# A change to a kernel

A Trainium2 kernel in Tile. Each change is traced through the code before it is run; then its result is given, and at the end why.

## The inputs

From the reference program:

~~~python
kernel_name = 'mk_adj_preln_d4_adj_128_3893f7'
~~~

The reference program's inputs, by name, type and shape:

~~~text
x: float32 [2708, 128]
adj: float32 [2708, 2708]
L1_gnn_msg_w: float32 [128, 256]
L1_gnn_msg_b: float32 [128]
L1_gnn_upd_w: float32 [128, 256]
L1_gnn_upd_b: float32 [128]
L1_gnn_ln_w: float32 [128]
L1_gnn_ln_b: float32 [128]
L2_gnn_W_msg: float32 [128, 128]
L2_gnn_b_msg: float32 [128]
L2_gnn_W_ih: float32 [384, 128]
L2_gnn_W_hh: float32 [384, 128]
L2_gnn_b_ih: float32 [384]
L2_gnn_b_hh: float32 [384]
L3_gnn_ff0_w: float32 [2, 128, 128]
L3_gnn_ff1_w: float32 [2, 128, 128]
L3_gnn_attn_w: float32 [2, 256]
L3_gnn_g1: float32 [128]
L3_gnn_b1: float32 [128]
L3_gnn_g2: float32 [128]
L3_gnn_b2: float32 [128]
~~~

## The kernel

This version passes the check below. Parts that the changes do not touch are left out, as marked.

~~~python
from contextlib import ExitStack
import concourse.bass as bass
import concourse.tile as tile
from concourse import mybir
from concourse._compat import with_exitstack
from concourse.masks import make_identity
F32 = mybir.dt.float32
BF16 = mybir.dt.bfloat16
AF = mybir.ActivationFunctionType
ALU = mybir.AluOpType
AX = mybir.AxisListType
U16 = mybir.dt.uint16
# ... lines 13 to 16 left out
N = 2708
D = 128
NT = (N + P - 1) // P
# ... lines 20 to 31 left out
GROUPS = [(t, min(4, NT - t)) for t in range(0, NT, 4)]
# ... lines 33 to 38 left out
def listed_layers(ctx: ExitStack, tc: tile.TileContext, x, adj, w, out, flag):
# ... lines 40 to 99 left out
    def turn(dst, p, rows, k, first=0, copy=None):
        for q in range(k):
            m = size(first + q)
            nc.tensor.transpose(p[:, q * P : q * P + m], rows(q)[0:m, :], ident[0:m, 0:m])
# ... lines 104 to 125 left out
    before = keep.tile([P, P], BF16, name="before")
# ... lines 127 to 155 left out
    def turn_rows(g):
        t, k = GROUPS[g]
        c, n = span(t, k)
        turn(hT[:, c : c + n], bank("p_h1"), lambda q: h[:, t + q, :], k, t, nc.scalar.copy)
    def blocks_of(g):
        return 4 * g, min(4, NB - 4 * g)
    def destinations(g):
# ... lines 163 to 176 left out
    def split_destinations(g):
# ... lines 178 to 218 left out
    sump = l0.enter_context(tc.tile_pool(name="l0p", bufs=4, space=PSUM))
# ... lines 220 to 222 left out
    LAST = len(GROUPS) - 1
# ... lines 224 to 227 left out
    def load_cut(c, s):
        g0, gk = GROUPS[s]
        lo, hi = window(c)
        if c < LAST:
# ... lines 232 to 243 left out
    def mask_near(c, s):
# ... lines 245 to 247 left out
        for n in range(g0, g0 + gk):
            m = size(n)
            for b in near_blocks(n):
# ... lines 251 to 254 left out
                p = lastp if c == LAST else marked
                v = nears[n, b] = p.tile([P, JB], F32, name=f"near{n}_{b}" if c == LAST else "near")
# ... lines 257 to 261 left out
    def list_cut(c, s, n):
        m = size(n)
        lo = window(c)[0]
        units = []
        for b in range(4 * c, min(4 * c + 4, NB)):
            if b in near_blocks(n):
                units.append((b, nears.pop((n, b))[0:m, 0 : width(b)]))
            elif n < LATER:
                units.insert(0, (b, cuts[c, s][0:m, n - GROUPS[s][0], b * JB - lo : b * JB - lo + width(b)]))
        for k in range(0, len(units), 2):
            for b, v in units[k : k + 2]:
                nc.vector.max(val[0:m, n, b, :], v)
            for b, v in units[k : k + 2]:
                nc.vector.max_index(col[0:m, n, b, :], val[0:m, n, b, :], v)
# ... lines 276 to 287 left out
                sump.tile([P, CH], F32, name="sums")[:, 0 : 2 * (D + 1)].rearrange("p (q d) -> p q d", q=2)
# ... lines 289 to 297 left out
                )
        todo = list(range(g0, g0 + gk))
        js = list(range(t0, t0 + tk))
        turns = [js[q : q + 2] for q in range(0, tk, 2)] if gk < 4 == tk else [[j] for j in js]
        for js in turns:
            p = turnp.tile([P, CH], F32, name="p_T")
            k, n = size(js[0]), len(js)
            for i, j in enumerate(js):
                for q in range(gk):
                    m, e = size(g0 + q), j * P - lo
                    nc.tensor.transpose(
                        p[0:k, i * iw + q * P : i * iw + q * P + m], a[0:m, q, e : e + k], ident[0:m, 0:m]
                    )
            aT = turned.tile([P, CH], F32, name="aT")
            nc.scalar.copy(aT[0:k, 0 : n * iw], p[0:k, 0 : n * iw])
            write_one()
            written.append((
                adjT[0:k, js[0] : js[0] + n, i0 : i0 + iw], aT[0:k, 0 : n * iw].rearrange("p (j i) -> p j i", j=n)
            ))
            if c > 0 and todo and gk == 4:
                products(todo.pop(0))
        for n in todo:
            products(n)
        if c == s:
            for q in range(gk):
                m = size(g0 + q)
                e = (g0 + q) * P - lo
                dg = marked.tile([P, P], F32, name="dg", bufs=2)
                nc.gpsimd.tensor_tensor(dg[0:m, 0:m], a[0:m, q, e : e + m], ident[0:m, 0:m], ALU.mult)
                nc.scalar.activation(
                    dg[0:m, 0:m], dg[0:m, 0:m], AF.Copy, accum_out=own[0:m, g0 + q : g0 + q + 1]
                )
    def invert(g):
        t, k = GROUPS[g]
        r = inv[:, t : t + k]
        for b in range(0, k, 2):
            sums = last_sums if g == LAST else accs[g][b // 2]
            nc.vector.reciprocal(r[:, b : b + 2], sums[:, :, D])
        nc.vector.tensor_scalar(lim[:, 0:k], r, FMAX, None, ALU.min)
        nc.vector.scalar_tensor_tensor(r, r, FMAX, lim[:, 0:k], op0=ALU.is_le, op1=ALU.mult)
    def sums_of(g, q):
        return (last_sums if g == LAST else accs[g][q // 2])[:, q % 2, 0:D]
    def spread(g):
        t, k = GROUPS[g]
        part_x = pool.tile([P, 4, D], F32, bufs=1, name="part_x")
        for q in range(k):
            nc.scalar.activation(part_x[:, q, :], sums_of(g, q), AF.Identity, scale=inv[:, t + q : t + q + 1])
        nc.gpsimd.tensor_tensor(xs[:, t : t + k, :], xs[:, t : t + k, :], part_x[:, 0:k, :], ALU.add)
    def enter(g):
        t, k = GROUPS[g]
        invert(g)
        for q in range(k):
            m = size(t + q)
            nc.vector.scalar_tensor_tensor(
                xs[0:m, t + q, :], sums_of(g, q)[0:m, :], inv[0:m, t + q : t + q + 1], xs[0:m, t + q, :],
                op0=ALU.mult, op1=ALU.add,
            )
        state["m", g] = moments(tiles_of(xs, t, k), "n1")
    def rows(g):
        t, k = GROUPS[g]
        scale_rows(tiles_of(h, t, k), tiles_of(xs, t, k), *factors(*state.pop(("m", g))), AF.Relu)
    ordered.enter_context(tc.manual_schedule())
    load_cut(0, 0)
    load_rest()
    for s in range(1, RING):
        load_cut(0, s)
    nc.vector.tensor_scalar(offdiag, ident, -1.0, 1.0, ALU.mult, ALU.add)
    nc.gpsimd.memset(last_sums, 1.0)
    nc.gpsimd.memset(h0[:, :, D], 1.0)
    state["m", -1] = moments(tiles_of(xs, 0, 4), "n0")
    for q in range(2):
        nc.gpsimd.memset(wheres[q], 0.0)
    order = [(c, s) for c in range(LAST) for s in range(len(GROUPS))]
    mask_near(0, 0)
    for i, (c, s) in enumerate(order):
        g0, gk = GROUPS[s]
        list_cut(c, s, g0)
        if i == 0:
            scale_rows(
                [h0[:, q, 0:D] for q in range(4)], tiles_of(xs, 0, 4), *factors(*state.pop(("m", -1))), AF.Relu
# ... lines 378 to 384 stand in the diff
        if i > 0 and i - 1 + RING < len(order):
            load_cut(*order[i - 1 + RING])
        if c == LAST - 2:
            load_cut(LAST, s)
        if i == 0:
            sum_rows(*GROUPS[1])
        work_cut(c, s)
        if c == 0:
            for stage, g in (
                ((sum_rows, 2), (sum_squares, 1), (sum_rows, 3), (sum_squares, 2), (normal_rows, 1)),
                ((sum_rows, 4), (sum_squares, 3), (normal_rows, 2)),
                ((sum_rows, 5), (sum_squares, 4), (normal_rows, 3)),
                ((sum_squares, 5), (normal_rows, 4)),
                ((normal_rows, 5),),
# ... lines 399 to 417 stand in the diff
        if (c, s) == (0, 3):
            nc.sync.dma_start(msg_wT, w["msg_wT"])
            nc.sync.dma_start(upd_wT, w["upd_wT"])
            for v, name in ((upd_b, "upd_b"), (ln_w, "ln_w"), (ln_b, "ln_b"), (msg_b, "msg_b")):
                nc.sync.dma_start(v, w[name].partition_broadcast(P))
        if (c, s) == (2, 3):
            W_msgT, W_ihT, W_hhT = load(late, "W_msgT"), load(late, "W_ihT"), load(late, "W_hhT")
            b_msg, b_ih, b_hh = load_columns(late, "b_msg"), load_columns(late, "b_ih"), load_columns(late, "b_hh")
            ff0T, ff0, ff1T = load(late, "ff0T"), load(late, "ff0"), load(late, "ff1T")
            attn = load_columns(late, "attn")
# ... lines 428 to 434 stand in the diff
    for q, k in ((0, P), (1, TAIL)):
        nc.scalar.copy(last_sums[0:k, q, :], accs[LAST][0][0:k, q, :])
    for s in range(len(GROUPS)):
        mask_near(LAST, s)
    l0.close()
    gate_b = late.tile([P, 2], F32, name="gate_b")
    half_b = late.tile([P, 1], F32, name="half_b")
    NX = 2 * D + 4
    w_x = late.tile([P, NX], F32, name="w_x")
    def late_weights():
        nc.vector.tensor_tensor(gate_b, b_ih[:, 0:2], b_hh[:, 0:2], ALU.add)
        nc.vector.tensor_scalar(gate_b, gate_b, 0.5, None, ALU.mult)
        nc.vector.tensor_scalar(half_b, b_hh[:, 2:3], 0.5, None, ALU.mult)
        nc.vector.tensor_copy(w_x[:, 0 : 2 * D], ff0T)
        for k in range(2):
            p = bank("p_w")[:, 0:2]
            nc.tensor.matmul(p, ff0[:, k, :], attn[:, 2 * k : 2 * k + 2], start=True, stop=True)
            nc.vector.tensor_copy(w_x[:, 2 * D + k : 2 * D + k + 1], p[:, 1:2])
            nc.vector.tensor_copy(w_x[:, 2 * D + 2 + k : 2 * D + 3 + k], p[:, 0:1])
    with (
        tc.tile_pool(name="l1i", bufs=2, reuse_waits="tile") as work,
        tc.tile_pool(name="l1w", bufs=1, reuse_waits="tile") as once,
        tc.tile_pool(name="l1s", bufs=4, reuse_waits="tile") as selpool,
        tc.tile_pool(name="l1b", bufs=3, reuse_waits="tile") as three,
        tc.tile_pool(name="l1y", bufs=2, space=PSUM, reuse_waits="tile") as ypool,
        tc.tile_pool(name="l1m", bufs=2, space=PSUM, reuse_waits="tile") as mpool,
        tc.tile_pool(name="l1p", bufs=1, space=PSUM, reuse_waits="tile") as acc,
        tc.tile_pool(name="l1r", bufs=1, space=PSUM, reuse_waits="tile") as rpool,
    ):
        def split(dst, src, rest):
            nc.scalar.copy(dst[0], src)
            nc.vector.tensor_tensor(rest, src, dst[0], ALU.subtract)
            nc.scalar.copy(dst[1], rest)
            nc.gpsimd.tensor_tensor(dst[2], rest, dst[1], ALU.subtract)
        def count_rows(t):
            some = work.tile([P, NB, S], BF16, name="some")
            nc.vector.tensor_scalar(some, val[:, t, :, :], 0.0, None, ALU.is_gt)
            with nc.allow_low_precision("counts up to 8"):
                nc.vector.reduce_sum(rows_n[:, t, :], some, AX.X)
        def compare(dst, numbers, op):
            n = numbers.shape[1]
            nc.vector.tensor_tensor(
                dst.rearrange("p b (x r) -> p b x r", r=R),
                count_h.rearrange("p (x r) -> p x r", r=R).unsqueeze(1).to_broadcast([P, n, P // R, R]),
                numbers.unsqueeze(2).to_broadcast([P, n, P // R, R]),
                op,
            )
        def load_late(t):
            units = late_blocks[(t - 1) * AT_ONCE : t * AT_ONCE] if t > 0 else []
            if not units:
                return
            cols = work.tile([P, WIDE, JB], F32, name="cols_a")
            state["late", t] = []
            for i, (n, b) in enumerate(units):
                m, k = size(n), width(b)
                nc.sync.dma_start(cols[0:m, i, 0:k], adj[n * P : n * P + m, b * JB : b * JB + k])
                state["late", t].append((n, b, cols[0:m, i, 0:k]))
        def list_late(t):
            units = state.pop(("late", t), [])
            for n, b, a in units:
                nc.vector.max(val[0 : size(n), n, b, :], a)
            for n, b, a in units:
                nc.vector.max_index(col[0 : size(n), n, b, :], val[0 : size(n), n, b, :], a)
        WIDE_AT = (len(late_blocks) + AT_ONCE - 1) // AT_ONCE + 1
        pieces = [(b, min(WIDE, NB - 1 - b)) for b in range(0, NB - 1, WIDE)]
        def load_wide():
            cols = state["wide"] = work.tile([P, WIDE, JB], F32, name="cols_a")
            for i, (b, k) in enumerate(pieces):
                nc.sync.dma_start(
                    cols[i * TAIL : (i + 1) * TAIL, 0:k, :],
                    adj[FULL * P : N, b * JB : (b + k) * JB].rearrange("r (b e) -> r b e", e=JB),
                )
        def list_wide():
            cols = state.pop("wide")
            tops = once.tile([P, WIDE, S], F32, name="tops")
            tops_at = once.tile([P, WIDE, S], U16, name="tops_at")
            rows_of = [TAIL * sum(k > q for b, k in pieces) for q in range(WIDE)]
            for q, m in enumerate(rows_of):
                nc.vector.max(tops[0:m, q, :], cols[0:m, q, :])
            for q, m in enumerate(rows_of):
# ... lines 515 to 520 left out
        def rank(t):
# ... lines 522 to 525 left out
        def describe(t):
# ... lines 527 to 531 left out
        def select_rows(t):
# ... lines 533 to 544 left out
                st["line"] = work.tile([P, HP], F32, name="line")
# ... lines 546 to 558 left out
            slot = work.tile([P, NB], F32, name="slot")
# ... lines 560 to 611 left out
        def columns(t):
# ... lines 613 to 707 left out
        def update(g, step):
# ... lines 709 to 723 left out
            rows = tiles_of(u, 0, k)
            if step == 1:
                nc.scalar.activation(u[:, 0:k, :], u[:, 0:k, :], AF.Gelu)
            if step == 2:
                nc.vector.tensor_tensor(u[:, 0:k, :], u[:, 0:k, :], h[:, t : t + k, :], ALU.add)
                ups[g].append(moments(rows, "n1u"))
            if step in (3, 6):
                ups[g].append(factors(*ups[g].pop()))
            if step == 4:
                scale_rows(rows, rows, *ups[g].pop(), AF.Identity)
                for v, op in ((ln_w, ALU.mult), (ln_b, ALU.add)):
                    nc.gpsimd.tensor_tensor(u[:, 0:k, :], u[:, 0:k, :], v.unsqueeze(1).to_broadcast([P, k, D]), op)
            if step == 5:
                nc.vector.tensor_tensor(xs[:, t : t + k, :], xs[:, t : t + k, :], u[:, 0:k, :], ALU.add)
                ups[g].append(moments(tiles_of(xs, t, k), "n2"))
            if step == 7:
                scale_rows(tiles_of(h, t, k), tiles_of(xs, t, k), *ups[g].pop(), AF.Relu)
                ups.pop(g)
        def updates(t):
            for g, (first, k) in enumerate(GROUPS):
                step = t - (first + k + 1)
                if 0 <= step < STEPS:
                    update(g, step)
        GB = (NB + 3) // 4
        def period(t, between=()):
            now, c, b, a = (0 <= t + q < NT for q in range(4))
            last = 0 <= t - 1 < NT
            if c and not between:
                put_values(t + 1)
            for k in range(GB):
                for step in between[k : k + 1]:
                    step()
                if now:
                    combine(t, k)
                if k == 0 and c:
                    pass_on(t + 1)
                if k == 1 and a:
                    rank(t + 3)
                if k == 1 and last:
                    gather(t - 1, GB - 2)
                elif k in (3, 5) and now:
                    gather(t, k - 3)
                if now:
                    activate(t, k)
                if k == 1 and last:
                    gather(t - 1, GB - 1)
                    close_tile(t - 1)
                elif k in (3, 5) and now:
                    gather(t, k - 2)
                if k == 1:
                    if now and t % 2 == 0 and t + 2 < NT:
                        project(t // 2 + 1)
                    for g, (first, n) in enumerate(GROUPS):
                        if t == first + n + 1:
                            mix(g)
                if k in (1, 2) and b:
                    fetch(t + 2, k - 1)
                if k == 1 and a:
                    describe(t + 3)
                if k == 2:
                    if now and t % 2 == 0 and t + 2 < NT:
                        sources(t // 2 + 1)
                    if a:
                        select_rows(t + 3)
                    if now and t + 4 < NT:
                        count_rows(t + 4)
                    updates(t)
                if k > 0 and c:
                    put_more(t + 1, k)
                if k == 3 and c:
                    columns(t + 1)
                if k == 3 and b:
                    place(t + 2)
                if k == 4 and a:
                    finish_rows(t + 3)
                if k == 4:
                    load_late(t + 1)
                    if t + 1 == WIDE_AT:
                        load_wide()
                if k == GB - 1:
                    list_late(t)
                    if t == WIDE_AT:
                        list_wide()
        def fetch_both(t):
            for half in range(2):
                fetch(t, half)
# ... lines 810 to 817 stand in the diff
                nc.vector.reduce_sum(rows_n[:, 1:4, :], some4, AX.X)
        def close_lists(_):
# ... lines 820 to 832 stand in the diff
        putpool = puts.enter_context(tc.tile_pool(name="l1q", bufs=2, reuse_waits="tile"))
        for step, n in ((put_values, 0), (put_rest, 0), (finish_rows, 2)):
            step(n)
        if True:
            period(0)
            for t in range(1, NT + 1):
                period(t)
            for t in range(NT + 1, NT + 1 + STEPS):
                updates(t)
        ordered.close()
        puts.close()
        over = fix.tile([P, 2], F32, name="over1")
        many = once.tile([P, NT, NB], BF16, tag="picked", name="many")
        nc.vector.tensor_tensor(many, ends, rows_n, ALU.add)
        nc.vector.tensor_scalar(many, many, float(E), None, ALU.is_gt)
        nc.vector.reduce_sum(over[:, 0:1], many, AX.XY)
        nc.vector.tensor_scalar(many, val[:, :, :, S - 1], 0.0, None, ALU.is_gt)
        nc.vector.reduce_sum(over[:, 1:2], many, AX.XY)
        nc.vector.tensor_tensor(flag, over[:, 0:1], over[:, 1:2], ALU.add)
    lists.close()
    l3 = ctx.enter_context(tc.tile_pool(name="l3", bufs=1))
    h3 = l3.tile([P, NT, D], F32, name="h3")
    mask = l3.tile([P, NT, N], U8, name="mask")
    hv = l3.tile([P, NT, 2, D + 1], F32, name="hv")
    lift = l3.tile([P, NT, 2], F32, name="lift")
    row = l3.tile([P, 2, N], F32, name="row")
    score = l3.tile([P, NT, 4], F32, name="score")
    nc.gpsimd.memset(score[:, NT - 1, :], 0.0)
    nc.gpsimd.memset(hv[:, NT - 1, :, :], 0.0)
    nc.gpsimd.memset(lift[:, NT - 1, :], 0.0)
    nc.gpsimd.memset(mask[:, NT - 1, :], 0)
    ident_8 = l3.tile([P, P], U8, name="ident_8")
    nc.vector.tensor_copy(ident_8, ident)
    PIECE = 5
    below = l3.tile([P, 3 * len(GROUPS) * ((NT + PIECE - 1) // PIECE)], F32, name="below")
    nc.gpsimd.memset(below, 0.0)
    looked = []
    RUNS = ((0, 3), (3, 8), (11, 8), (19, 3))
    MOST = 8
    accs = ctx.enter_context(tc.tile_pool(name="l23p", bufs=1, space=PSUM))
    clock = [0.0]
    following = []
    def follow(steps):
        following.append([steps, clock[0]])
    def spend(units):
        clock[0] += units
    def advance():
        for f in list(following):
            while f[1] <= clock[0]:
                wait = next(f[0], None)
                if wait is None:
                    following.remove(f)
                    break
                f[1] = clock[0] + wait
    ready = set()
    padded = []
    def weigh(run, unit, pool):
        c, n = span(*run)
        j, k = divmod(unit, 2)
        wt = pool.tile([P, n], F32, name="wt") if n == run[1] * P else padded[unit % len(padded)]
        nc.vector.scalar_tensor_tensor(
            wt[:, 0:n], row[:, k, c : c + n], lift[:, j, k : k + 1], mask[:, j, c : c + n],
            op0=ALU.max, op1=ALU.mult,
        )
        return wt
    def products(run, numbers, pool, ahead, before=None):
        banks = None
        wts = []
        units = 2 * NT
        touched = set()
        for u in range(units + ahead):
            if u < units:
                while u // 2 not in ready:
                    spend(0.5)
                    advance()
                wts.append(weigh(run, u, pool))
            v = u - ahead
            if v < 0:
                continue
            if v == 0:
# ... lines 913 to 935 left out
        sums = [banks[s // 3][:, s % 3, :] for s in range(2 * rn)]
# ... lines 937 to 945 left out
    def evacuate(run, banks):
# ... lines 947 to 953 left out
        while s < 2 * rn:
# ... lines 955 to 958 left out
            elif s + k - 1 in tails:
# ... lines 960 to 965 left out
    def close(run, sums, first):
# ... lines 967 to 980 left out
        rows = tiles_of(att, 0, n)
        mv = moments(rows, "n4")
        yield 4.5
        scale_rows(rows, rows, *factors(*mv), AF.Identity)
# ... lines 985 to 1019 left out
    def close_run(run, sums, apart=9):
# ... lines 1021 to 1200 left out
def dense_layers(ctx: ExitStack, tc: tile.TileContext, x, adj, w, out):
# ... lines 1202 to 1243 left out
    def layer_norm(dst, src, groups, relu=False, gain=None, shift=None):
        with tc.tile_pool(name="ln", bufs=1) as pool:
# ... lines 1246 to 1264 left out
            elif gain is None:
# ... lines 1266 to 1270 left out
    def rows_to_T(dst, rows):
        for t0 in range(0, NT, 4):
            p = bank("p_rT")
            ts_ = range(t0, min(t0 + 4, NT))
            for k, t in enumerate(ts_):
                nc.tensor.transpose(p[:, k * P : k * P + size(t)], rows[0 : size(t), t, :], ident[0 : size(t), 0 : size(t)])
# ... lines 1277 to 1289 left out
    layer_norm(h, xs, NT, relu=True)
# ... lines 1291 to 1323 left out
    layer_norm(h, xs, NT, relu=True)
    with tc.tile_pool(name="l1", bufs=1) as keep:
# ... lines 1326 to 1337 left out
        with (
            tc.tile_pool(name="l1a", bufs=1) as apool,
            tc.tile_pool(name="l1s", bufs=2) as spool,
            tc.tile_pool(name="l1r", bufs=3) as rpool,
            tc.tile_pool(name="l1g", bufs=3) as gpool,
            tc.tile_pool(name="l1p", bufs=2, space=PSUM) as bpool,
        ):
            for t in range(NT):
# ... lines 1346 to 1353 left out
                for r0 in range(0, m, 4):
                    rows = rpool.tile([P, N], BF16, name="rows")
                    for q in range(4):
                        nc.sync.dma_start(rows[32 * q : 32 * q + 3, :], parts[r0 + q : r0 + q + 1, :, :])
                    for q in range(4):
# ... lines 1359 to 1361 left out
                        for s in range(2):
                            b = bpool.tile([P, 3 * CH], F32, name="b")
                            for c in range(0, HALF, CH):
                                n = min(CH, HALF - c)
                                nc.tensor.matmul(
                                    b[:, c : c + n],
                                    ones[32 * q : 32 * q + 3, :],
                                    rows[32 * q : 32 * q + 3, s * HALF + c : s * HALF + c + n],
# ... lines 1370 to 1388 left out
        layer_norm(u, u, NT, gain=ln_w, shift=ln_b)
        nc.vector.tensor_tensor(xs, xs, u, ALU.add)
    layer_norm(h, xs, NT, relu=True)
# ... lines 1392 to 1449 left out
    layer_norm(h, xs, NT, relu=True)
# ... lines 1451 to 1611 left out
~~~

## The check

Each version is built for the chip and then run in the instruction-level simulator with its race detector on. The run must end, and the outputs must be finite and agree with the reference within bounds. A version can fail by a data race, a semaphore race, a deadlock, NaN or inf, wrong values, a read of memory that it has not written, or a refusal by the build. The simulator fills memory that was never written with NaN and refuses most reads of bytes that still belong to an earlier tile. Tile gives a tile its slot at its first write; tiles of one tag take their slots in the order in which the code first writes them, while other ready work may be reordered; a deadlock over slots is found when the kernel is built.

## Change 1, to the kernel above

~~~diff
--- before.py
+++ after.py
@@ -378,7 +378,7 @@
             )
         for n in range(g0 + 1, g0 + gk):
             list_cut(c, s, n)
-        if c > 0 and s == 0:
+        if c > 0 and s == 1:
             invert(c - 1)
         if i + 1 < len(order):
             mask_near(*order[i + 1])
@@ -399,19 +399,20 @@
                 (),
             )[s]:
                 stage(h0, *GROUPS[g]) if stage is normal_rows else stage(*GROUPS[g])
-        elif s == 1:
+        elif s == 0:
+            if c > 1:
+                turn_rows(c - 2)
+        elif s == 2:
             spread(c - 1)
-        elif s == 2:
+        elif s == 3:
             sum_rows(*GROUPS[c - 1])
-        elif s == 3:
+        elif s == 4:
             sum_squares(*GROUPS[c - 1])
-        elif s == 4:
+        elif s == 5:
             normal_rows(h, *GROUPS[c - 1])
-        elif s == 5:
-            turn_rows(c - 1)
-        if c > 1 and s == 0:
+        if c > 1 and s == 1:
             destinations(c - 2)
-        if c > 1 and s == 2:
+        if c > 1 and s == 3:
             split_destinations(c - 2)
         if c == LAST - 1 and s > 0:
             work_cut(LAST, s - 1)
@@ -428,7 +429,12 @@
             gain1, shift1, gain2, shift2 = (load_columns(late, v) for v in ("g1", "b1", "g2", "b2"))
             nc.gpsimd.tensor_copy(src_self[:, 0, :], msg_wT[:, 0, :])
             nc.gpsimd.tensor_tensor(src_self[:, 1, :], msg_wT[:, 0, :], msg_wT[:, 1, :], ALU.add)
+    def list_last(n):
+        list_cut(LAST, n // 4, n)
+    for n in range(4):
+        list_last(n)
     enter(LAST - 1)
+    turn_rows(LAST - 2)
     destinations(LAST - 2)
     work_cut(LAST, LAST)
     write_one()
@@ -810,8 +816,6 @@
         def put_rest(t):
             for k in range(1, GB):
                 put_more(t, k)
-        def list_last(n):
-            list_cut(LAST, n // 4, n)
         def count_next(_):
             nc.vector.tensor_scalar(some4, val[:, 1:4, :, :], 0.0, None, ALU.is_gt)
             with nc.allow_low_precision("counts up to 8"):
@@ -820,13 +824,13 @@
             ending.close()
         puts = ExitStack()
         for step, n in (
-            (list_last, 0), (count_rows, 0), (rank, 0), (list_last, 1), (select_rows, 0), (describe, 0), (rows, 4),
-            (list_last, 2), (list_last, 3), (count_next, 0), (turn_rows, 4), (split_destinations, 3),
+            (count_rows, 0), (rank, 0), (list_last, 4), (select_rows, 0), (describe, 0), (rows, 4),
+            (list_last, 5), (list_last, 6), (count_next, 0), (turn_rows, 4), (split_destinations, 3),
             (finish_rows, 0), (fetch_both, 0), (rank, 1), (destinations, 4), (enter, 5), (place, 0), (pass_on, 0),
             (sources, 0), (select_rows, 1), (split_destinations, 4), (rows, 5), (describe, 1),
-            *((list_last, n) for n in range(4, 10)), (columns, 0), (turn_rows, 5), (destinations, 5),
+            *((list_last, n) for n in range(7, 12)), (columns, 0), (turn_rows, 5), (destinations, 5),
             (finish_rows, 1), (fetch_both, 1), (rank, 2), (split_destinations, 5), (place, 1), (select_rows, 2),
-            *((list_last, n) for n in range(10, 16)), (describe, 2), *((list_last, n) for n in range(16, NT)),
+            *((list_last, n) for n in range(12, 17)), (describe, 2), *((list_last, n) for n in range(17, NT)),
             (close_lists, 0),
         ):
             step(n)
~~~

### Trace

1. Hunks in diff order.
 - `invert(c - 1)` moves from s == 0 to s == 1. It reads `accs[c - 1]` (PSUM, pool `l0p`, name `sums`) and writes `inv` and `lim`.
 - In the chain for c > 0, `spread` moves from s 1 to 2, `sum_rows` from 2 to 3, `sum_squares` from 3 to 4 and `normal_rows` from 4 to 5. `turn_rows(c - 1)` at s 5 becomes `turn_rows(c - 2)` at s 0 of the next c. These touch `accs`, `xs`, `h`, `hT`.
 - `destinations(c - 2)` moves from s 0 to 1, and `split_destinations(c - 2)` from 2 to 3.
 - After the loop, `list_last` is defined earlier and run for n = 0..3, and `turn_rows(LAST - 2)` is added after `enter(LAST - 1)`. These touch `val`, `col`, `cuts[5, 0]`, `h`, `hT`.
 - The later definition of `list_last` is removed.
 - The step list drops n = 0..3 and regroups the others.

2. Constants. N = 2708 and D = 128. `turn` and the slices take P as the partition count, 128, so NT = 22. GROUPS is (0,4), (4,4), (8,4), (12,4), (16,4), (20,2), LAST = 5, and `order` runs c = 0..4 by s = 0..5.

3. Does each group still get turned, and before its destinations? The new s == 0 arm gives `turn_rows(0)`, `turn_rows(1)`, `turn_rows(2)` at c = 2, 3, 4. The line after `enter(LAST - 1)` gives group 3, and the step list gives 4 and 5. For group 0, `normal_rows(h, ...)` stands at (1, 5), `turn_rows(0)` at (2, 0) and `destinations(0)` at (2, 1). For group 3, `normal_rows` is at (4, 5), then `turn_rows(LAST - 2)`, then `destinations(LAST - 2)`. All six are covered in the right order.

4. Is `inv` written before `spread` reads it? At c = 1, `invert(0)` is before `work_cut(1, 1)` and `spread(0)` follows at s = 2. For c = 4, `invert(3)` is at (4, 1) and `spread(3)` at (4, 2). Values are in order. The next question is how long `accs` now stays live.

5. Slots of `sums`. The pool is `sump = ... name="l0p", bufs=4, space=PSUM`. Each tile holds two row tiles: `sums_of` indexes `accs[g][q // 2]` and then `q % 2`. So a group of four has two tiles, and group 5 has one, as `accs[LAST][0][0:k, q, :]` reads. Taking slots in order of first write:
 - accs[0]: slots 0, 1; accs[1]: slots 2, 3.
 - accs[2]: slots 0, 1; accs[3]: slots 2, 3.
 - accs[4]: slots 0, 1; accs[5]: the slot of accs[3]'s first tile.
 Three groups overlap only at c = 4, because there `if c == LAST - 1 and s > 0: work_cut(LAST, s - 1)` opens accs[5] beside accs[4].

6. Middle trip: c = 2. accs[2] is first written in the work of (2, 0) and needs accs[0]'s slots. The last reader of accs[0] is `spread(0)`, now at (1, 2). It stands well before, so this recycle closes. Likewise accs[4] at (4, 0) needs accs[2], last read by `spread(2)` at (3, 2). That closes too.

7. Last trip: c = 4. Before the change, trip s = 1 ran `work_cut(4, 1)`, then `spread(3)` in the chain, and only then `work_cut(5, 0)`. accs[3] had had its last reader when accs[5] asked for a slot. After the change, trip s = 1 runs `invert(3)`, `work_cut(4, 1)`, no chain arm (the arms for c > 0 are now 0, 2, 3, 4, 5), `destinations(2)`, then `work_cut(5, 0)`. `spread(3)` is in trip s = 2, later in the code.

8. Does `work_cut(5, 0)` really write accs[5] that early? For s = 0, gk = 4, and for c = 5, tk = 2, so `js` is [20, 21] and `gk < 4 == tk` is false: turns are [20] and [21]. After the first turn's transposes and `nc.scalar.copy(aT...)`, the line `if c > 0 and todo and gk == 4: products(todo.pop(0))` calls the products of row tile 0, and the rest follow under `for n in todo`. These are TensorE writes to the new tile. Part of the allocation line and the matmul lines is left out, but the printed `sump.tile([P, CH], F32, name="sums")` is the source of the tiles that accs names.

9. Live tiles at that write: accs[4] has two (work of c = 4 goes on to s = 5, then `enter(4)` reads it), accs[3] has two, and accs[5] asks for a fifth. The pool has four. The wanted slot is accs[3]'s first tile, whose remaining readers are the four `nc.scalar.activation(part_x[:, q, :], sums_of(g, q), ...)` of `spread(3)`; q = 0 and 1 read that tile.

10. Could the scheduler lift `spread(3)` ahead? The loop runs under `ordered.enter_context(tc.manual_schedule())`, entered before `load_cut(0, 0)` and closed only by `ordered.close()` far below, so the code's order stands. Per engine, the wait closes into a ring:
 - TensorE: products of `work_cut(5, 0)` wait for the slot, hence for ScalarE's `spread(3)`.
 - TensorE: the transposes of turn [21] stand behind those products.
 - ScalarE: the copy to `aT` for turn [21] waits for those transposes.
 - ScalarE: `spread(3)` stands behind that copy, and behind the copies of `work_cut(4, 2)` too.
 The Trainium skill's PSUM page says that ScalarE's queue is strict FIFO and that TensorE's matmuls start and complete in program order, so neither queue can step round the other. This is a deadlock on every schedule that keeps the code's order.

11. Remaining places. `list_last(0..3)` now precedes `mask_near(LAST, s)`. `list_cut` pops `nears` only where `b in near_blocks(n)`, and with c = 5 b starts at 20. `near_blocks` is left out, so whether any of those blocks counts as near row tiles 0..3 cannot be read. Otherwise it reads `cuts[5, 0]`, loaded by `load_cut(LAST, s)` at c = 3.

12. Does the step list still list every row tile? 0..3 run early, then 4, 5, 6, then `range(7, 12)`, `range(12, 17)` and `range(17, NT)`: 22 tiles, each once. `rank(0)` and `count_next` on `val[:, 1:4, ...]` come after tiles 0..3. Nothing is missed.

13. Weighing. Value order, coverage and list order hold as far as printed. The one fault is the fifth `sums` tile, asked for at (4, 1) before `spread(3)` at (4, 2) gives back its slot. It arises at the build, before any value is computed, so it would be met first. The forecast is a deadlock over the PSUM slots of `l0p`; the small doubt left is in the hidden allocation lines.

Verdict before the run: it deadlocks (chance of passing: 4 in 100).

### Result

The version deadlocked.

~~~text
DeadlockException: Deadlock detected!
Tile sums_2571 (needed by I-2580, InstMatmult from kernel.py::295) is waiting for a slot of tag 'sums' (without tag= or offset=, a tile's tag is its name) of pool 'l0p' (bufs=4); all of that tag's slots are held by sums_1892, sums_1893, sums_2423, sums_2424.
If the tiles on a line above must be live at the same time, raise bufs= for their tag or give some of them another tag.
  line 1600, in kernel: with tile.TileContext(nc) as tc:
~~~

## Trying a fix

Steps 7 to 10 found this fault: `sums_2571` is the fifth tile, the first of accs[5]; `sums_1892` and `sums_1893` are likely accs[3], `sums_2423` and `sums_2424` accs[4]. A repair must place `spread(3)` before `work_cut(5, 0)`; the arm at `s == 1` does, leaving every other shift.

~~~diff
--- before.py
+++ after.py
@@ -403,5 +403,5 @@
             if c > 1:
                 turn_rows(c - 2)
-        elif s == 2:
+        elif s == 1:
             spread(c - 1)
         elif s == 3:
~~~

In trip (4, 1) the order becomes `invert(3)`, `work_cut(4, 1)`, `spread(3)`, `work_cut(5, 0)`, so the last readers of accs[3] stand before the fifth tile's first write, and four slots suffice. `inv` is still written first, and `sum_rows` still follows at s = 3. The remaining risk is a second fault that the deadlock hid: the early `list_last` calls rest on the left-out `near_blocks`. That weighs little. Chance of passing: 90 in 100.

The patched version passed the check.

The run confirms that with `spread(c - 1)` at s == 1 the slots of `sums` suffice, and that no second fault shows in the simulator; it was not run on a chip. The patch cures the fault. It gives up the one-trip shift of `spread` for c = 1 to 4, though trace steps 5 to 7 find the need only at c = 4. The try says that a repair must place `spread(3)` before `work_cut(5, 0)`, and that is too strong: starting the work of the last cut after `spread(3)`, or more `bufs` where PSUM has room, would also answer the slot count. That was not run. The shifts of `invert`, the later stages and the lists stay. Those hunks passed only together, so none is proven alone.

## Why change 1 failed

A pooled tile gets its slot at its first write and must find one that is free, or given back by accesses that do not themselves wait for that write, by data or by the order that `manual_schedule()` keeps per engine. The rule comes from the check's description of slots and from `bufs=4`. That `manual_schedule()` keeps the code's order is inferred from its name and its use; both runs agree with it. Before change 1, `spread` at s == 1 stood ahead of `work_cut(LAST, s - 1)` in the same trip and protected that request.

On a chip. The build stops while the instructions are being ordered, so no program exists and nothing reaches a chip.

The trace in hindsight. Steps 7 to 10 decided the verdict: the slot count and the order of trip (4, 1) hold, and both runs agree with them. Step 8 slips in one detail: `todo.pop(0)` also takes row tile 1 after turn [21], so only row tiles 2 and 3 are left to `for n in todo`.

Step 8 rested partly on left-out lines, since the body of `products` and part of the tile's allocation are not printed; the message's matmul at the blocked tile supports its reading. Step 10's ring through the copy for turn [21] follows from the printed order, but the message reports only the slot wait. Step 11's doubt about `near_blocks` led to no failure: the patched version keeps the same early `list_last` calls, and it passed.

To carry over. When the last use of a pooled tile is moved later in hand-ordered code, count the live tiles of its tag at each first write of a new one and compare the count with `bufs=`. Look above all at a trip that starts the next group's work early.
